# A change to a kernel

A Trainium2 kernel in raw Bass. Each change is traced through the code before it is run; then its result is given, and at the end why.

## The inputs

From the reference program:

~~~python
kernel_name = 'mk_macaron_d1_jaxref_r8_0dc3fc'
~~~

The reference program's inputs, by name, type and shape:

~~~text
L0_attn_hidden_states: float32 [16, 256, 128]
L0_attn_Wq: float32 [128, 128]
L0_attn_Wk: float32 [128, 128]
L0_attn_Wv: float32 [128, 128]
L0_attn_Wo: float32 [128, 128]
L0_ffn_gate_w: float32 [8, 128]
L0_ffn_expert_bias: float32 [8]
L0_ffn_w1: float32 [8, 128, 352]
L0_ffn_w2: float32 [8, 352, 128]
L0_ffn_w3: float32 [8, 128, 352]
~~~

## The kernel

This version passes the check below. Parts that the changes do not touch are left out, as marked.

~~~python
from contextlib import ExitStack
import concourse.bass as bass
import numpy as np
from concourse import mybir
P = 128
BATCH, SEQ, D = 16, 256, 128
HEADS, HD = 16, 8
PAIRS = HEADS // 2
EXPERTS, HIDDEN, TOP_K = 8, 352, 2
TILES = BATCH * SEQ // P
HALVES = 2
TH = TILES // HALVES
NB = BATCH // HALVES
NT = TOP_K * TH + EXPERTS - 1
NP = TOP_K * TH // 2
NS = EXPERTS - 1
NL = NP + NS
HC = -(-HIDDEN // P)
HT = HIDDEN - (HC - 1) * P
WROW = 2 * HIDDEN + HC * D
WRING = 4
# ... lines 22 to 31 stand in the diff
ROWS = 64
F32, BF16, I32 = mybir.dt.float32, mybir.dt.bfloat16, mybir.dt.int32
ALU, ACT, AX = mybir.AluOpType, mybir.ActivationFunctionType, mybir.AxisListType
C_ID, C_BEFORE, C_ONES = 0, P, 2 * P
# ... lines 36 to 39 left out
C_PART = C_SEG + EXPERTS * TH
C_TOK = C_PART + 1
C_IOTA = C_TOK + KT
C_END = C_IOTA + P
def constants():
    c = np.zeros((P, C_END), np.float32)
    c[:, C_ID:C_ID + P] = np.eye(P)
    c[:, C_BEFORE:C_BEFORE + P] = np.triu(np.ones((P, P)), 1)
    c[:, C_ONES:C_ONES + P] = 1
    c[:, C_REV:C_STEP] = EXPERTS - np.arange(EXPERTS)
    c[:, C_STEP:C_TILE] = P * np.arange(TH)
    c[:, C_TILE:C_TILE + NP] = np.arange(NP)
# ... lines 52 to 58 stand in the diff
    if value > 0:
        eng.wait_ge(sem, value)
def aside(sides, i):
    for side, ticks, settle in sides:
        advance(side, ticks, i)
        if i == settle:
            for _ in side:
                pass
def advance(side, ticks, i):
    for _ in range(ticks(i)):
        next(side, None)
def build(nc, x, xt, wq, wk, wv, wo, gate, bias, experts, consts, out):
    with ExitStack() as ctx:
        def sb(name, shape, dt=F32):
            return ctx.enter_context(nc.sbuf_tensor(name, shape, dt))
        def sem(name):
            return ctx.enter_context(nc.semaphore(name))
        X = sb("X", [P, TILES, D])
        CT = sb("CT", [P, C_END])
        WR = sb("WR", [P, WRING, WROW])
# ... lines 79 to 82 left out
        stats6 = sb("stats6", [P, TH, 6])
        mean, var, rstd, rough = ([sb(f"{n}{h}", [P, TH]) for h in range(HALVES)]
                                  for n in ("mean", "var", "rstd", "rough"))
        shift = [sb(f"shift{h}", [P, TH]) for h in range(HALVES)]
        amean, arstd = sb("amean", [P, TILES]), sb("arstd", [P, TILES])
        msum, mdiff, msq, rr = (sb(n, [P, TH]) for n in ("msum", "mdiff", "msq", "rr"))
        half_power = sb("half_power", [P, TH])
        xn = sb("xn", [P, TH, D])
# ... lines 91 to 100 left out
        coef = sb("coef", [P, TOP_K, TH])
# ... lines 102 to 108 left out
        passed = sb("passed", [P, NL, EXPERTS])
        slot_f = sb("slot_f", [P, TOP_K, TH])
        slot = [sb(f"slot{h}", [P, TOP_K, TH], I32) for h in range(HALVES)]
        expert_f = sb("expert_f", [P, NL])
        expert = [sb(f"expert{h}", [P, NL], I32) for h in range(HALVES)]
# ... lines 114 to 133 stand in the diff
        xa, xaT = sb("xa", [P, 2, D]), sb("xaT", [P, SEQ])
        split = sb("split", [P, 2, 3, SEQ], BF16)
        resid = sb("resid", [P, 2, SEQ])
        QS = [sb(f"QS{q}", [P, PAIRS, SEQ], BF16) for q in range(3)]
        KS = [sb(f"KS{q}", [P, PAIRS, SEQ], BF16) for q in range(3)]
# ... lines 139 to 148 left out
        PS = [banks[:, b, :] for b in range(8)]
        s_x = [sem(f"s_x{h}") for h in range(HALVES)]
        s_const = sem("s_const")
        s_wl = [sem(f"s_wl{r}") for r in range(WRING)]
        s_half = sem("s_half")
# ... lines 154 to 168 stand in the diff
        s_st = [sem(f"s_st{r}") for r in range(RING)]
        GC = 4
        s_gath = [[sem(f"s_gath{h}_{c}") for c in range(GC)] for h in range(HALVES)]
        s_comb = sem("s_comb")
        s_out = sem("s_out")
        s_xa, s_at, s_ate, s_qk, s_v, s_ve = (sem(n) for n in ("s_xa", "s_at", "s_ate", "s_qk", "s_v", "s_ve"))
        s_hi, s_res, s_mid, s_lo = (sem(n) for n in ("s_hi", "s_res", "s_mid", "s_lo"))
        s_wr = [sem(f"s_wr{q}") for q in range(2)]
        s_stack = [[sem(f"s_stack{q}_{c}") for c in range(2)] for q in range(3)]
        s_mrow = [sem(f"s_mrow{q}") for q in range(3)]
        s_s, s_max, s_nm, s_nmt, s_nmte = (sem(n) for n in ("s_s", "s_max", "s_nm", "s_nmt", "s_nmte"))
        s_sc, s_exp2, s_av, s_ove = (sem(n) for n in ("s_sc", "s_exp2", "s_av", "s_ove"))
        s_ot, s_on, s_ont, s_onte, s_proj, s_add = (sem(n) for n in ("s_ot", "s_on", "s_ont", "s_onte",
                                                                     "s_proj", "s_add"))
        s_wa, s_vzero = sem("s_wa"), sem("s_vzero")
        chain = [0]
        def link(eng, ins):
            chain[0] += 1
            ins.then_inc(s_dve, 1)
            eng.wait_ge(s_dve, chain[0])
        block = ctx.enter_context(nc.Block())
        def norm_stats(eng, h, tiles, mean):
            for t in range(0, TH, 4):
                for i in range(t, t + 4):
# ... lines 193 to 237 stand in the diff
            eng.wait_ge(s_lge, (1, 2, 2 + NB, 2 + BATCH)[g])
            over_e = lambda a: a.unsqueeze(2).to_broadcast([P, TH, EXPERTS])
            over_t = lambda a: a.unsqueeze(1).to_broadcast([P, TH, EXPERTS])
            rev = over_t(CT[:, C_REV:C_STEP])
            link(eng, eng.tensor_tensor(shifted[:], over_e(mean[h][:, :]), over_t(gsum), ALU.mult))
            half = raw[:, EXPERTS * (1 + h * TH):EXPERTS * (1 + (h + 1) * TH)].rearrange("p (t e) -> p t e", e=EXPERTS)
            link(eng, eng.tensor_tensor(shifted[:], half, shifted[:], ALU.subtract))
            yield
            link(eng, eng.tensor_tensor(logits[:], shifted[:], over_e(rstd[h][:, :]), ALU.mult))
# ... lines 247 to 253 stand in the diff
            link(eng, eng.reciprocal(total[:], total[:]))
            yield
            link(eng, eng.tensor_tensor(score[:], weight[:], over_e(total[:, :]), ALU.mult))
            link(eng, eng.tensor_tensor(biased[:], score[:], over_t(BIAS[:, :]), ALU.add))
# ... lines 258 to 270 left out
            link(eng, eng.tensor_tensor(taken[:].rearrange("p e t -> p t e"), chosen[:, 0], chosen[:, 1],
                                        ALU.add))
            eng.tensor_reduce(rowsum[:], taken[:], AX.X, ALU.add).then_inc(s_rowsum, 1)
            yield
            for k in range(TOP_K):
# ... lines 276 to 295 stand in the diff
            et = [P, EXPERTS, TH]
            link(eng, eng.tensor_tensor(over[:], counts.unsqueeze(2).to_broadcast(et),
                                        CT[:, C_STEP:C_TILE].unsqueeze(1).to_broadcast(et), ALU.is_gt))
            link(eng, eng.tensor_reduce(tiles_of[:], over[:], AX.X, ALU.add))
# ... lines 300 to 318 left out
            eng.scalar_tensor_tensor(limit[:], pairs_of[:], 2.0 * P, before, ALU.mult, ALU.subtract)\
               .then_inc(s_lgread, 1)
            eng.wait_ge(s_lgread, 2 * g + 1)
# ... lines 322 to 336 left out
            flat_slot = slot[h][:].rearrange("p k t -> p (k t)")
            eng.tensor_scalar(tile_of[:], flat_slot, 7, None, ALU.arith_shift_right).then_inc(s_slot, 1)
            eng.tensor_scalar(pos[:], flat_slot, P - 1, None, ALU.bitwise_and).then_inc(s_slot, 1)
            eng.wait_ge(s_slot, 2 * (g + 1))
# ... lines 341 to 362 stand in the diff
                link(eng, eng.tensor_tensor(passed[:, first:last, :],
                                            CT[:, C_TILE + first:C_TILE + last].unsqueeze(2).to_broadcast(ne),
                                            end[:, :].unsqueeze(1).to_broadcast(ne), ALU.is_ge))
            yield
# ... lines 367 to 383 stand in the diff
            flat = rows[:].rearrange("p k t d -> p (k t d)")
            if h == 0:
                eng.matmul(where[:, 0:EXPERTS], ones, GATE[:], start=True, stop=True)
            for i in range(TH):
                c = EXPERTS * (i + 1 - h)
                last = eng.matmul(where[:, c:c + EXPERTS], flat[:, (h * TH + i) * P:(h * TH + i + 1) * P], GATE[:],
# ... lines 390 to 396 stand in the diff
            wait(eng, s_lgread, 2 * g)
# ... lines 398 to 459 stand in the diff
                eng.wait_ge(s_lg, 2)
                for r in range(RING):
                    eng.wait_ge(s_st[r], stored((g + 1) * NL - 1 - (((g + 1) * NL - 1 - r) % RING)))
            if n % (KT // GC) == 0:
                wait(eng, s_comb, GC * (g - 1) + n * GC // KT + 1)
            eng.indirect_dma_start(rows[:, k, t, :], None, slots_out[h],
                                   bass.IndirectOffsetOnAxis(ap=slot[h][:, k, t:t + 1], axis=0))\
               .then_inc(s_gath[h][t * GC // TH], 16)
        def combine_part(eng, g, h, c):
            per = TH // GC
            eng.wait_ge(s_gath[h][c], 16 * TOP_K * per * (g // HALVES + 1))
            a, b = (rows[:, k, c * per:(c + 1) * per, :] for k in range(TOP_K))
            xc = X[:, h * TH + c * per:h * TH + (c + 1) * per, :]
            link(eng, eng.tensor_tensor(a, a, b, ALU.add))
            eng.scalar_tensor_tensor(xc, a, 0.5, xc, ALU.mult, ALU.add).then_inc(s_comb, 1)
# ... lines 475 to 478 left out
        def expert_sync(eng, first, last):
            lag = 2
            def weights(i):
                g, l, w, row = load_of(i)
# ... lines 483 to 485 left out
                wait(eng, s_y, i - WRING + 1)
                eng.dma_start(WR[:, i % WRING, :], experts[bass.ds(e, 1), :, :].squeeze(0))\
                   .then_inc(s_wl[i % WRING], 16)
            def rows_out(i):
                g, l, w, row = load_of(i)
# ... lines 491 to 494 left out
            for i in range(first, last + lag + 2):
                if i < last:
                    weights(i)
                if i - lag - 2 >= first:
                    rows_out(i - lag - 2)
# ... lines 500 to 506 stand in the diff
                done.then_inc(s_xt, 1)
            def up(i):
                g, l, w, row = load_of(i)
                n, x, r = w * P, xeT[:, i % 2, 0:w * P], i % WRING
                eng.wait_ge(s_wl[r], 16 * (i // WRING + 1))
                eng.wait_ge(s_xte, i + 1)
                wait(eng, s_act, i - 1)
                for c in range(HC - 1):
                    done = eng.matmul(PS[2 + 2 * (i % 2)][:, c * n:(c + 1) * n], WR[:, r, c * P:(c + 1) * P], x,
                                      start=True, stop=True)
                done.then_inc(s_u1, 1)
                wait(eng, s_hidtail, i)
                for k in range(2):
                    done = eng.matmul(PS[6][0:HT, k * n:(k + 1) * n],
                                      WR[:, r, (k + 1) * HIDDEN - HT:(k + 1) * HIDDEN], x, start=True, stop=True)
                done.then_inc(s_tail, 1)
                wait(eng, s_hid, i - 1)
                for c in range(HC - 1):
                    done = eng.matmul(PS[3 + 2 * (i % 2)][:, c * n:(c + 1) * n],
                                      WR[:, r, HIDDEN + c * P:HIDDEN + (c + 1) * P], x, start=True, stop=True)
                done.then_inc(s_u3, 1)
            def down(i):
                g, l, w, row = load_of(i)
                eng.wait_ge(s_hidtail, i + 1)
                eng.wait_ge(s_hid, i + 1)
                wait(eng, s_ye, i)
                for a in range(w):
                    for c in range(HC):
                        k = P if c < HC - 1 else HT
                        done = eng.matmul(PS[1][:, a * D:(a + 1) * D],
# ... lines 537 to 539 left out
                done.then_inc(s_y, 1)
# ... lines 541 to 549 left out
        def expert_scalar(eng, first, last, *sides):
            def turned(i):
                g, l, w, row = load_of(i)
                eng.wait_ge(s_xt, i + 1)
                wait(eng, s_u3, i - 1)
                eng.copy(xeT[:, i % 2, 0:w * P], PS[0][:, 0:w * P]).then_inc(s_xte, 1)
            turned(first)
            for i in range(first, last + 1):
                if i < last:
                    g, l, w, row = load_of(i)
                    n = w * P
                    eng.wait_ge(s_u1, i + 1)
                    wait(eng, s_hid, i - 1)
# ... lines 563 to 567 left out
                if i > first:
                    g, l, w, row = load_of(i - 1)
                    r = (i - 1) % RING
                    eng.wait_ge(s_y, i)
                    wait(eng, s_st[r], stored(i - 1 - RING))
# ... lines 573 to 589 stand in the diff
                wait(eng, s_y, i - 1)
                eng.tensor_tensor(hidT[0:HT, i % 2, 2 * n:3 * n], PS[6][0:HT, n:2 * n], act1[0:HT, i % 2, 2 * n:3 * n],
                                  ALU.mult).then_inc(s_hidtail, 1)
                eng.wait_ge(s_u3, i + 1)
                eng.wait_ge(s_act, i + 1)
                eng.tensor_tensor(hidT[:, i % 2, 0:2 * n], PS[3 + 2 * (i % 2)][:, 0:2 * n], act1[:, i % 2, 0:2 * n],
                                  ALU.mult).then_inc(s_hid, 1)
                aside(sides, i)
        scale = float(HD) ** -0.5
# ... lines 599 to 601 left out
        def attention_tensor(eng, side, ticks):
            for n in range(-3, BATCH + 1):
                ahead, nxt, now, done = (0 <= n + 3 < BATCH, 0 <= n + 1 < BATCH, 0 <= n < BATCH, 0 <= n - 1 < BATCH)
                for u in range(PAIRS):
# ... lines 606 to 619 left out
                    if ahead and u == 0:
                        m = n + 3
                        eng.wait_ge(s_xa, 2 * (m + 1))
                        wait(eng, s_ve, m)
                        wait(eng, s_nmte, n + 1)
# ... lines 625 to 727 left out
        def attention_scalar(eng, side, ticks):
            for n in range(-3, BATCH + 1):
                ahead, nxt, now, done = (0 <= n + 3 < BATCH, 0 <= n + 1 < BATCH, 0 <= n < BATCH, 0 <= n - 1 < BATCH)
                for u in range(PAIRS):
                    if now:
                        wait(eng, s_av, PAIRS // 2 * n + u // 2 - 1)
                        for k in range(2):
                            f = 2 * (PAIRS * n + u) + k
                            eng.wait_ge(s_sc, f + 1)
                            eng.activation(PT[:, u % 4, 1 - k].rearrange("p t n -> p (t n)"), PS[f % 3], ACT.Exp,
                                           scale=scale).then_inc(s_exp2, 1)
# ... lines 739 to 753 left out
                    if u == 2 and ahead:
# ... lines 755 to 758 left out
                        wait(eng, s_av, PAIRS // 2 * n)
# ... lines 760 to 763 left out
                    if u == 3 and nxt:
# ... lines 765 to 767 left out
                        eng.copy(nmT[:], PS[6][0:4 * PAIRS, :].bitcast(BF16)[:, 0:SEQ]).then_inc(s_nmte, 1)
                    if u == 6 and done:
                        eng.wait_ge(s_ont, n)
                        wait(eng, s_proj, n - 1)
# ... lines 772 to 777 left out
        def raw_read(eng, m):
            eng.wait_ge(s_lg, m + 3)
            c = EXPERTS * (1 + 2 * m)
            eng.copy(raw[:, c:c + 2 * EXPERTS], PS[6][:, SEQ:SEQ + 2 * EXPERTS]).then_inc(s_lge, 1)
        def read_values(eng, n, i):
            eng.wait_ge(s_av, PAIRS // 2 * n + 2 * (i + 1))
            wait(eng, s_ot, 2 * n)
            eng.copy(oT[:, 2 * i:2 * i + 2, :].rearrange("p c n -> p (c n)"), PS[5][:, :]).then_inc(s_ove, 1)
        def normed_pair(eng, n):
            wait(eng, s_at, n)
            for i in range(2):
# ... lines 789 to 795 stand in the diff
                for u in range(PAIRS):
                    if u == 2 and ahead:
                        eng.wait_ge(s_hi, n + 4)
                        eng.tensor_tensor(resid[:], PS[6][:, :].rearrange("p (s n) -> p s n", s=2),
                                          split[:, :, 0, :], ALU.subtract).then_inc(s_res, 1)
                    todo = maxima_of(n, u)
                    if todo is not None:
                        m, pair = todo
                        for e in range(2):
                            f = 2 * (PAIRS * m + pair) + e
                            eng.wait_ge(s_s, f + 1)
                            if pair == 0 and e == 0:
                                wait(eng, s_nm, m)
                            eng.tensor_reduce(mx[:, :, e, pair], PS[3 + e][:, :].rearrange("p (q n) -> p q n", q=2),
                                              AX.X, ALU.max).then_inc(s_max, 1)
                    if u == 2 and ahead:
                        eng.wait_ge(s_mid, n + 4)
                        eng.tensor_tensor(split[:, :, 2, :], resid[:], split[:, :, 1, :], ALU.subtract).then_inc(s_lo, 1)
                    if u == 2 and nxt:
                        eng.wait_ge(s_max, 2 * PAIRS * (n + 2))
                        wait(eng, s_nmt, n + 1)
# ... lines 817 to 819 left out
                        eng.scalar_tensor_tensor(n4[:, :, 1, :], m4, -1.0, n4[:, :, 0, :], ALU.mult,
                                                 ALU.subtract).then_inc(s_nm, 1)
                    if u in (4, 5) and done:
                        qt = u - 4
                        eng.wait_ge(s_ot, 2 * n - 1 + qt)
                        sums = PS[6][:, :].rearrange("p (a c) -> p a c", c=32)
                        link(eng, eng.reciprocal(rsum[:, qt, :], sums[:, :, HD]))
                        wait(eng, s_ont, n - 1)
                        eng.tensor_tensor(on[:, qt, :].rearrange("p (a d) -> p a d", d=HD), sums[:, :, 0:HD],
                                          rsum[:, qt, :].unsqueeze(2).to_broadcast([P, HEADS, HD]),
                                          ALU.mult).then_inc(s_on, 1)
                    if u == 6 and 0 <= n + 4 < BATCH:
                        normed_pair(eng, n + 4)
                    if u == 7 and done:
                        eng.wait_ge(s_proj, n)
# ... lines 835 to 841 stand in the diff
                    stack(eng, n + 2, 0)
                    stack(eng, n + 2, 1)
                if 0 <= n + 1 < BATCH:
                    m = n + 1
                    eng.wait_ge(s_nmte, m + 1)
                    for t in range(2):
                        eng.dma_start(QS[m % 3][STACK + t:STACK + t + ROWS + 1:ROWS],
                                      nmT[2 * PAIRS * t:2 * PAIRS * (t + 1), :]).then_inc(s_mrow[m % 3], 16)
                if n + 3 < BATCH:
# ... lines 851 to 856 left out
                    for s, reps in ((0, 2), (1, 3)):
                        parts = 6 // reps
                        eng.dma_start(flat[s, :, 0:6, :].rearrange("c (a b) n -> c a (b n)", a=reps),
                                      split[:, s, 0:parts, :].rearrange("c b n -> c (b n)").unsqueeze(1)
                                      .to_broadcast([P, reps, parts * SEQ])).then_inc(s_wr[w], 16)
                    eng.dma_start(flat[0, :, 6, :], split[:, 0, 0, :]).then_inc(s_wr[w], 16)
                    eng.dma_start(flat[1, :, 6, :], split[:, 1, 2, :]).then_inc(s_wr[w], 16)
        def stack(eng, m, c):
            q, w = m % 3, m % 2
            eng.wait_ge(s_wr[w], 64 * (m // 2 + 1))
            wait(eng, s_sc, 2 * (PAIRS * (m - 3) + 4 * (c + 1)))
            pairs = slice(4 * c, 4 * c + 4)
            for e in range(2):
                for side, dst in ((0, QS[q]), (1, KS[q])):
# ... lines 871 to 876 stand in the diff
            sp.dma_start(X[:, 0:TH, :], xv[:, 0:TH, :]).then_inc(s_x[0], 16)
            sp.dma_start(CT[:], consts).then_inc(s_const, 16)
            turned_x = rows[:].rearrange("p k t d -> p (k t d)")
# ... lines 880 to 882 left out
            sp.dma_start(BIAS[:], bias.partition_broadcast(P)).then_inc(s_const, 16)
            sp.dma_start(X[:, TH:TILES, :], xv[:, TH:TILES, :]).then_inc(s_x[1], 16)
# ... lines 885 to 891 left out
            for h in range(HALVES):
                for c in range(GC):
                    tiles = slice(h * TH + c * TH // GC, h * TH + (c + 1) * TH // GC)
                    sp.wait_ge(s_comb, GC * (HALVES + h) + c + 1)
                    sp.dma_start(ov[:, tiles, :], X[:, tiles, :]).then_inc(s_out, 16)
            sp.wait_ge(s_out, 16 * HALVES * GC)
        @block.gpsimd
        def _(pool):
            pool.memset(half_power[:], -0.5).then_inc(s_half, 1)
# ... lines 901 to 906 left out
            for q in range(4):
                pool.memset(V1[q][:, :, :, HD:32], 0.0).then_inc(s_vzero, 1)
            pool.wait_ge(s_vzero, 10)
# ... lines 910 to 954 stand in the diff
            act.copy(raw[:, 0:EXPERTS * (TH + 1)], PS[7][:, 0:EXPERTS * (TH + 1)]).then_inc(s_lge, 1)
            act.wait_ge(s_lg, 2)
            act.copy(raw[:, EXPERTS * (TH + 1):], PS[0][:, 0:EXPERTS * TH]).then_inc(s_lge, 1)
# ... lines 958 to 964 stand in the diff
            for _ in side:
                pass
            expert_scalar(act, HALVES * NL, 2 * HALVES * NL, (route_scalar(act, 3), early(2), 3 * NL - 2))
        @block.tensor
        def _(pe):
# ... lines 970 to 972 left out
            for _ in route_tensor(pe, 0):
                pass
            pe.wait_ge(s_lge, 2)
            expert_tensor(pe, 0, HALVES * NL, (route_tensor(pe, 1), early(0), NL - 2))
# ... lines 977 to 983 stand in the diff
            for _ in side:
                pass
            pe.wait_ge(s_exp2, 2 * PAIRS * BATCH)
            pe.wait_ge(s_ove, 2 * BATCH)
            pe.wait_ge(s_add, BATCH)
            pe.wait_ge(s_lge, BATCH + 2)
            expert_tensor(pe, HALVES * NL, 2 * HALVES * NL, (route_tensor(pe, 3), early(2), 3 * NL - 2))
        @block.vector
# ... lines 992 to 1021 stand in the diff
                pass
def chained(*programs):
    for p in programs:
        yield from p
def kernel(L0_attn_hidden_states, L0_attn_Wq, L0_attn_Wk, L0_attn_Wv, L0_attn_Wo, L0_ffn_gate_w,
# ... lines 1027 to 1034 left out
    def by_expert(w1, w2, w3):
# ... lines 1036 to 1039 left out
        for c in range(HC):
            part = w2[:, c * P:(c + 1) * P, :]
# ... lines 1042 to 1058 left out
~~~

## The check

Each version is built for the chip and then run in the instruction-level simulator with its race detector on. The run must end, and the outputs must be finite and agree with the reference within bounds. A version can fail by a data race, a semaphore race, a deadlock, NaN or inf, wrong values, a read of memory that it has not written, or a refusal by the build. The simulator fills memory that was never written with NaN and refuses most reads of bytes that still belong to an earlier tile. The race detector takes semaphore waits and drains, with what follows from them, as order. Queue order serves between TensorE's matmuls and transposes, except in the row-tile case below; on another engine it does not order a compute instruction's write after an earlier compute instruction's read, whatever the distance. It also counts as data races, when nothing orders them, two engines on one PSUM bank and 32-partition quadrant, reads included; two matmuls from different row tiles of one tiling mode into one bank and quadrant; and two Pool instructions in which different Q7 cores both read or both write the same 16 partitions, the cores being counted from each operand's start partition. A wait on an engine's compute instruction covers its earlier compute instructions. Most reads of SBUF or PSUM bytes last written under another tensor's name are refused, padding included.

## Change 1, to the kernel above

~~~diff
--- before.py
+++ after.py
@@ -22,10 +22,10 @@
 LN_EPS = 1e-5
 FAR = 1e30
 TWO_ONES = float(np.uint32(0x3F803F80).view(np.float32))
-SIDE = PAIRS * (NB + 1 - 2)
 RG = TH // 4
 RING = 4
-XR = 12
+XR = 16
+LEAD = 5
 KT = TOP_K * TH
 NTERM = 7
 STACK = HD * NTERM
@@ -52,7 +52,7 @@
     c[:, C_TILE + NP:C_SEG] = np.arange(NS)
     c[:, C_SEG:C_PART] = np.tile(np.arange(TH) > 0, EXPERTS)
     c[:, C_PART] = np.arange(P)
-    c[:, C_TOK:C_IOTA] = np.tile(P * (1 + np.arange(TH)), TOP_K)
+    c[:, C_TOK:C_IOTA] = P * (1 + np.arange(KT))
     c[:, C_IOTA:C_END] = np.arange(P)
     return c
 def wait(eng, sem, value):
@@ -114,20 +114,20 @@
         rows = sb("rows", [P, TOP_K, TH, D])
         pos, tile_of = sb("pos", [P, KT], I32), sb("tile_of", [P, KT], I32)
         posb, tileb = sb("posb", [P, KT], BF16), sb("tileb", [P, KT], BF16)
-        partb, rest = sb("partb", [P, 3, KT], BF16), sb("rest", [P, KT])
-        iota = sb("iota", [P, P], BF16)
-        hot = sb("hot", [P, KT, P], BF16)
-        there = sb("there", [P, KT, NT], BF16)
-        brow = sb("brow", [P, 5, KT, NT], BF16)
-        id_f, sum_f = sb("id_f", [P, NT]), sb("sum_f", [P, NT])
+        factor, offset = sb("factor", [P, TOP_K, TH]), sb("offset", [P, TOP_K, TH])
+        tokb = sb("tokb", [P, KT], BF16)
+        count = sb("count", [P, P, KT], BF16)
+        hot = sb("hot", [P, P, KT], BF16)
+        there = sb("there", [P, NT, KT], BF16)
+        brow = sb("brow", [P, 2, NT, KT], BF16)
+        id_f = sb("id_f", [P, NT])
         idx = [sb(f"idx{h}", [P, NT], I32) for h in range(HALVES)]
-        sc = [sb(f"sc{h}", [P, NT]) for h in range(HALVES)]
         xe = sb("xe", [P, XR, 2, D])
         xeT = sb("xeT", [P, 2, 2 * P])
         act1 = sb("act1", [P, 2, HC * 2 * P])
         hidT = sb("hidT", [P, 2, HC * 2 * P])
         ye = sb("ye", [P, RING, 2, D])
-        normed_rows = [nc.dram_tensor(f"normed_rows{h}", [TH * P, D], F32).ap() for h in range(HALVES)]
+        routed_rows = [nc.dram_tensor(f"routed_rows{h}", [TOP_K * TH * P, D], F32).ap() for h in range(HALVES)]
         slots_out = [nc.dram_tensor(f"slots_out{h}", [NT * P, D], F32).ap() for h in range(HALVES)]
         WQ, WK, WV, WO = (sb(n, [P, D]) for n in ("WQ", "WK", "WV", "WO"))
         identb = sb("identb", [P, P], BF16)
@@ -154,15 +154,15 @@
         s_dve = sem("s_dve")
         s_var, s_pow = sem("s_var"), sem("s_pow")
         s_xr, s_rt, s_rte, s_lg = sem("s_xr"), sem("s_rt"), sem("s_rte"), sem("s_lg")
-        s_lge, s_rstd = sem("s_lge"), sem("s_rstd")
+        s_lge = sem("s_lge")
         s_xtr = [sem(f"s_xtr{h}") for h in range(HALVES)]
         s_shift, s_exp = sem("s_shift"), sem("s_exp")
         s_rowsum, s_count = sem("s_rowsum"), sem("s_count")
         s_slot, s_expert, s_lgread = sem("s_slot"), sem("s_expert"), sem("s_lgread")
-        s_xn = [sem(f"s_xn{h}") for h in range(HALVES)]
+        s_coef = sem("s_coef")
+        s_xn = [sem(f"s_xn{c}") for c in range(RG)]
         s_hot, s_inv, s_idx = sem("s_hot"), sem("s_inv"), sem("s_idx")
         s_xe = [sem(f"s_xe{r}") for r in range(XR)]
-        s_scaled = sem("s_scaled")
         s_xt, s_xte, s_u1, s_tail, s_u3 = sem("s_xt"), sem("s_xte"), sem("s_u1"), sem("s_tail"), sem("s_u3")
         s_act, s_acttail, s_hid, s_hidtail = sem("s_act"), sem("s_acttail"), sem("s_hid"), sem("s_hidtail")
         s_y, s_ye = sem("s_y"), sem("s_ye")
@@ -193,45 +193,44 @@
                     chain[0] += 1
                     eng.bn_stats(stats6[:, i, :], tiles[:, i, :]).then_inc(s_dve, 1)
                 yield
-            yield from norm_sums(eng, h, mean)
-        def norm_sums(eng, h, mean):
+            yield from norm_sums(eng, h, slice(0, TH), mean)
+        def norm_sums(eng, h, t, mean):
             eng.wait_ge(s_dve, chain[0])
-            link(eng, eng.tensor_tensor(msum[:], stats6[:, :, 1], stats6[:, :, 4], ALU.add))
-            link(eng, eng.tensor_tensor(mdiff[:], stats6[:, :, 1], stats6[:, :, 4], ALU.subtract))
-            link(eng, eng.tensor_tensor(var[h][:], stats6[:, :, 2], stats6[:, :, 5], ALU.add))
-            yield
-            link(eng, eng.tensor_scalar(mean, msum[:], 0.5, None, ALU.mult))
-            link(eng, eng.scalar_tensor_tensor(msq[:], mdiff[:], 0.25, mdiff[:], ALU.mult, ALU.mult))
-            link(eng, eng.tensor_scalar(var[h][:], var[h][:], 1.0 / D, LN_EPS, ALU.mult, ALU.add))
-            eng.tensor_tensor(var[h][:], var[h][:], msq[:], ALU.add).then_inc(s_var, 1)
-            yield
-        def norm_root(eng, n, h, rstd, done=None):
+            link(eng, eng.tensor_tensor(msum[:, t], stats6[:, t, 1], stats6[:, t, 4], ALU.add))
+            link(eng, eng.tensor_tensor(mdiff[:, t], stats6[:, t, 1], stats6[:, t, 4], ALU.subtract))
+            link(eng, eng.tensor_tensor(var[h][:, t], stats6[:, t, 2], stats6[:, t, 5], ALU.add))
+            yield
+            link(eng, eng.tensor_scalar(mean, msum[:, t], 0.5, None, ALU.mult))
+            link(eng, eng.scalar_tensor_tensor(msq[:, t], mdiff[:, t], 0.25, mdiff[:, t], ALU.mult, ALU.mult))
+            link(eng, eng.tensor_scalar(var[h][:, t], var[h][:, t], 1.0 / D, LN_EPS, ALU.mult, ALU.add))
+            eng.tensor_tensor(var[h][:, t], var[h][:, t], msq[:, t], ALU.add).then_inc(s_var, 1)
+            yield
+        def norm_root(eng, n, h, t, rstd):
             yield
             eng.wait_ge(s_pow, n + 1)
-            link(eng, eng.tensor_tensor(rr[:], rough[h][:], rough[h][:], ALU.mult))
-            link(eng, eng.scalar_tensor_tensor(rr[:], rr[:], -0.5, var[h][:], ALU.mult, ALU.mult))
-            last = eng.scalar_tensor_tensor(rstd, rr[:], 1.5, rough[h][:], ALU.add, ALU.mult)
-            if done is None:
-                link(eng, last)
-            else:
-                last.then_inc(done, 1)
-                eng.wait_ge(done, (0, 1, 4, 5).index(n) + 1)
-            yield
-        def finish_half(eng, g, h, n):
-            for c in range(GC):
-                combine_part(eng, g, h, c)
-                yield
-                for i in range(c * TH // GC, (c + 1) * TH // GC):
-                    eng.wait_ge(s_comb, GC * g + c + 1)
+            link(eng, eng.tensor_tensor(rr[:, t], rough[h][:, t], rough[h][:, t], ALU.mult))
+            link(eng, eng.scalar_tensor_tensor(rr[:, t], rr[:, t], -0.5, var[h][:, t], ALU.mult, ALU.mult))
+            link(eng, eng.scalar_tensor_tensor(rstd, rr[:, t], 1.5, rough[h][:, t], ALU.add, ALU.mult))
+            yield
+        def finish_group(eng, q):
+            h, per = q // 2, TH // GC
+            for c in range(q % 2 * 2, q % 2 * 2 + 2):
+                combine_part(eng, h, h, c)
+                yield
+                for i in range(c * per, (c + 1) * per):
+                    eng.wait_ge(s_comb, GC * h + c + 1)
                     chain[0] += 1
                     eng.bn_stats(stats6[:, i, :], X[:, h * TH + i, :]).then_inc(s_dve, 1)
                 yield
-            tiles = slice(h * TH, (h + 1) * TH)
-            yield from norm_sums(eng, h, amean[:, tiles])
-            yield from norm_root(eng, n, h, arstd[:, tiles])
+            t = group(q)
+            tiles = slice(h * TH + t.start, h * TH + t.stop)
+            yield from norm_sums(eng, h, t, amean[:, tiles])
+            yield from norm_root(eng, 2 + q, h, t, arstd[:, tiles])
+        def group(q):
+            return slice(q % 2 * TH // 2, (q % 2 + 1) * TH // 2)
         def route_norm(eng, n, h):
             yield from norm_stats(eng, h, X[:, h * TH:(h + 1) * TH, :], mean[h][:])
-            yield from norm_root(eng, n, h, rstd[h][:], s_rstd)
+            yield from norm_root(eng, n, h, slice(0, TH), rstd[h][:])
             link(eng, eng.scalar_tensor_tensor(shift[h][:], mean[h][:], -1.0, rstd[h][:], ALU.mult, ALU.mult))
         def route_vector(eng, g, h):
             xh = X[:, h * TH:(h + 1) * TH, :]
@@ -247,7 +246,7 @@
             link(eng, eng.tensor_reduce(colmax[:], logits[:], AX.X, ALU.max))
             yield
             eng.tensor_tensor(shifted[:], logits[:], over_e(colmax[:, :]), ALU.subtract).then_inc(s_shift, 1)
-            for _ in range(10):
+            for _ in range(12):
                 yield
             eng.wait_ge(s_exp, g + 1)
             link(eng, eng.tensor_reduce(total[:], weight[:], AX.X, ALU.add))
@@ -276,20 +275,17 @@
                 link(eng, eng.tensor_tensor(picked[:, k], chosen[:, k], score[:], ALU.mult))
             yield
             link(eng, eng.tensor_reduce(coef[:], picked[:], AX.X, ALU.add))
+            over_k = lambda a: a[h][:].unsqueeze(1).to_broadcast([P, TOP_K, TH])
+            wait(eng, s_xr, KT * g)
+            eng.tensor_tensor(factor[:], coef[:], over_k(rstd), ALU.mult).then_inc(s_coef, 1)
+            eng.tensor_tensor(offset[:], coef[:], over_k(shift), ALU.mult).then_inc(s_coef, 1)
             yield
             flat = lambda a: a[:].rearrange("p e t -> p (e t)")
             link(eng, eng.tensor_tensor_scan(flat(upto), CT[:, C_SEG:C_PART], flat(taken), 0.0,
                                              ALU.mult, ALU.add))
             link(eng, eng.tensor_tensor(place[:], upto[:], taken[:], ALU.subtract))
             yield
-            flat_coef = coef[:].rearrange("p k t -> p (k t)")
-            link(eng, eng.tensor_copy(partb[:, 0], flat_coef))
-            link(eng, eng.tensor_tensor(rest[:], flat_coef, partb[:, 0], ALU.subtract))
-            link(eng, eng.tensor_copy(partb[:, 1], rest[:]))
-            yield
-            link(eng, eng.tensor_tensor(rest[:], rest[:], partb[:, 1], ALU.subtract))
-            link(eng, eng.tensor_copy(partb[:, 2], rest[:]))
-            for _ in range(7):
+            for _ in range(12):
                 yield
             eng.wait_ge(s_count, g + 1)
             before, counts = PS[7][:, 0:EXPERTS], PS[7][:, EXPERTS:2 * EXPERTS]
@@ -341,22 +337,17 @@
             link(eng, eng.tensor_copy(tileb[:], tile_of[:]))
             link(eng, eng.tensor_copy(posb[:], pos[:]))
             yield
-            link(eng, eng.tensor_tensor(there[:], tileb[:].unsqueeze(2).to_broadcast([P, KT, NT]),
-                                        iota[:, 0:NT].unsqueeze(1).to_broadcast([P, KT, NT]), ALU.is_equal))
-            yield
-            eng.tensor_tensor(brow[:, 0], there[:], CT[:, C_TOK:C_IOTA].unsqueeze(2).to_broadcast([P, KT, NT]),
-                              ALU.mult).then_inc(s_hot, 1)
+            nk = [P, NT, KT]
+            link(eng, eng.tensor_tensor(there[:], tileb[:].unsqueeze(1).to_broadcast(nk), count[:, 0:NT, :],
+                                        ALU.is_equal))
+            yield
+            eng.tensor_tensor(brow[:, 0], there[:], tokb[:].unsqueeze(1).to_broadcast(nk), ALU.mult).then_inc(s_hot, 1)
             eng.tensor_scalar(brow[:, 1], there[:], CT[:, C_PART:C_PART + 1], None, ALU.mult).then_inc(s_hot, 1)
             yield
-            for v in range(3):
-                eng.tensor_tensor(brow[:, 2 + v], there[:], partb[:, v].unsqueeze(2).to_broadcast([P, KT, NT]),
-                                  ALU.mult).then_inc(s_hot, 1)
-                yield
-            for c in range(4):
-                part = slice(c * KT // 4, (c + 1) * KT // 4)
-                shape = [P, KT // 4, P]
-                eng.tensor_tensor(hot[:, part, :], iota[:].unsqueeze(1).to_broadcast(shape),
-                                  posb[:, part].unsqueeze(2).to_broadcast(shape), ALU.is_equal).then_inc(s_hot, 1)
+            for c in range(2):
+                part = slice(c * P // 2, (c + 1) * P // 2)
+                eng.tensor_tensor(hot[:, part, :], posb[:].unsqueeze(1).to_broadcast([P, P // 2, KT]),
+                                  count[:, part, :], ALU.is_equal).then_inc(s_hot, 1)
                 yield
             for first, last, end in ((0, NP, last_pair), (NP, NL, last_single)):
                 ne = [P, last - first, EXPERTS]
@@ -367,17 +358,14 @@
             link(eng, eng.tensor_reduce(expert_f[:], passed[:], AX.X, ALU.add))
             link(eng, eng.tensor_scalar(expert_f[:], expert_f[:], float(EXPERTS - 1), None, ALU.min))
             eng.tensor_copy(expert[h][:], expert_f[:]).then_inc(s_expert, 1)
-            for _ in range(7):
+            for _ in range(18):
                 yield
             eng.wait_ge(s_inv, g + 1)
             ids = PS[7][:, 0:2 * NT].rearrange("p (v j) -> p j v", v=2)
-            link(eng, eng.tensor_reduce(id_f[:], ids, AX.X, ALU.add))
+            eng.tensor_reduce(id_f[:], ids, AX.X, ALU.add).then_inc(s_lgread, 1)
+            eng.wait_ge(s_lgread, 2 * (g + 1))
             link(eng, eng.tensor_scalar(id_f[:], id_f[:], -float(P), 0.0, ALU.add, ALU.max))
             eng.tensor_copy(idx[h][:], id_f[:]).then_inc(s_idx, 1)
-            yield
-            sums = PS[7][:, 2 * NT:5 * NT].rearrange("p (v j) -> p j v", v=3)
-            eng.tensor_reduce(sc[h][:], sums, AX.X, ALU.add).then_inc(s_lgread, 1)
-            eng.wait_ge(s_lgread, 2 * (g + 1))
             yield
         def raw_logits(eng, h, where):
             eng.wait_ge(s_xtr[h], 16)
@@ -390,7 +378,7 @@
                                   start=True, stop=True)
             last.then_inc(s_lg, 1)
         def route_tensor(eng, g):
-            for _ in range(36):
+            for _ in range(38):
                 yield
             eng.wait_ge(s_rowsum, g + 1)
             wait(eng, s_lge, min(g + 1, 2))
@@ -398,62 +386,68 @@
             eng.matmul(PS[7][:, 0:EXPERTS], CT[:, C_BEFORE:C_BEFORE + P], rowsum[:], start=True, stop=True)
             eng.matmul(PS[7][:, EXPERTS:2 * EXPERTS], ones, rowsum[:], start=True, stop=True)\
                .then_inc(s_count, 1)
-            for _ in range(24):
+            for _ in range(32):
                 yield
             eng.wait_ge(s_lgread, 2 * g + 1)
-            for c in range(4):
-                eng.wait_ge(s_hot, 9 * g + 6 + c)
-                for i in range(c * KT // 4, (c + 1) * KT // 4):
-                    last = eng.matmul(PS[7][:, 0:5 * NT], hot[:, i, :], brow[:, :, i, :],
-                                      start=i == 0, stop=i == KT - 1)
-                if c == 3:
+            eng.wait_ge(s_hot, 4 * (g + 1))
+            for i in range(KT):
+                last = eng.matmul(PS[7][:, 0:2 * NT].rearrange("p (v j) -> p v j", v=2), hot[:, :, i], brow[:, :, :, i],
+                                  start=i == 0, stop=i == KT - 1)
+                if i == KT - 1:
                     last.then_inc(s_inv, 1)
-                yield
+                if i % 8 == 7:
+                    yield
         def route_scalar(eng, g):
             for _ in range(16):
                 yield
             eng.wait_ge(s_shift, g + 1)
             eng.activation(weight[:], shifted[:], ACT.Exp).then_inc(s_exp, 1)
-            yield
+            for _ in range(22):
+                yield
             h = g % HALVES
-            if g:
-                eng.wait_ge(s_xn[(g - 1) % HALVES], 16 * RG * ((g - 1) // HALVES + 1))
-            for i in range(TH):
-                eng.activation(xn[:, i, :], X[:, h * TH + i, :], ACT.Identity, bias=shift[h][:, i:i + 1],
-                               scale=rstd[h][:, i:i + 1]).then_inc(s_xr, 1)
-                if i % 4 == 3:
-                    eng.wait_ge(s_xr, TH * g + i + 1)
-                    eng.dma_start(normed_rows[h].rearrange("(t p) d -> p t d", p=P)[:, i - 3:i + 1, :],
-                                  xn[:, i - 3:i + 1, :]).then_inc(s_xn[h], 16)
-                if i % 2 == 1:
-                    yield
-        def root_gpsimd(eng, n):
+            eng.wait_ge(s_coef, 2 * (g + 1))
+            for i in range(KT):
+                k, t = i // TH, i % TH
+                if t % 4 == 0:
+                    wait(eng, s_xn[t // 4], 16 * (TOP_K * g + k))
+                eng.activation(xn[:, t, :], X[:, h * TH + t, :], ACT.Identity, bias=offset[:, k, t:t + 1],
+                               scale=factor[:, k, t:t + 1]).then_inc(s_xr, 1)
+                if t % 4 == 3:
+                    eng.wait_ge(s_xr, KT * g + i + 1)
+                    eng.dma_start(routed_rows[h].rearrange("(t p) d -> p t d", p=P)[:, i - 3:i + 1, :],
+                                  xn[:, t - 3:t + 1, :]).then_inc(s_xn[t // 4], 16)
+                yield
+        def root_gpsimd(eng, n, h, t=slice(0, TH)):
             eng.wait_ge(s_var, n + 1)
-            eng.tensor_tensor(rough[n % 2][:], var[n % 2][:], half_power[:], ALU.pow).then_inc(s_pow, 1)
+            eng.tensor_tensor(rough[h][:, t], var[h][:, t], half_power[:, t], ALU.pow).then_inc(s_pow, 1)
         def load_of(i):
             g, j = i // NL, i % NL
             if j % 3 == 2:
                 return g, NP + j // 3, 1, (2 * NP + j // 3) * P
             l = j - (j + 1) // 3
             return g, l, 2, 2 * l * P
-        def tiles_until(i):
-            return sum(load_of(k)[2] for k in range(i + 1))
         def landed(i):
             return 16 * sum(load_of(k)[2] for k in range(i % XR, i + 1, XR))
         def stored(i):
             return 16 * sum(load_of(k)[2] for k in range(i % RING, i + 1, RING))
-        def gather_in(eng, g, j):
-            i, h = g * NL + j, g % HALVES
-            _, l, w, row = load_of(i)
-            if j == 0:
-                eng.wait_ge(s_idx, g + 1)
-                eng.wait_ge(s_xn[h], 16 * RG * (g // HALVES + 1))
-            wait(eng, s_xt, i - XR + 1)
-            for a in range(w):
-                tile = row // P + a
-                eng.indirect_dma_start(xe[:, i % XR, a, :], None, normed_rows[h],
-                                       bass.IndirectOffsetOnAxis(ap=idx[h][:, tile:tile + 1], axis=0))\
-                   .then_inc(s_xe[i % XR], 16)
+        def gathers_in(eng, g):
+            h = g % HALVES
+            eng.wait_ge(s_idx, g + 1)
+            for c in range(RG):
+                eng.wait_ge(s_xn[c], 16 * TOP_K * (g + 1))
+            for i in range(g * NL, (g + 1) * NL):
+                _, l, w, row = load_of(i)
+                wait(eng, s_xt, i - XR + 1)
+                for a in range(w):
+                    tile = row // P + a
+                    eng.indirect_dma_start(xe[:, i % XR, a, :], None, routed_rows[h],
+                                           bass.IndirectOffsetOnAxis(ap=idx[h][:, tile:tile + 1], axis=0))\
+                       .then_inc(s_xe[i % XR], 16)
+                    yield
+        def gathers_out(eng, g):
+            for n in range(KT):
+                gather_out(eng, g, n)
+                yield
         def gather_out(eng, g, n):
             h, t, k = g % HALVES, n // TOP_K, n % TOP_K
             if n == 0:
@@ -500,7 +494,7 @@
         def expert_tensor(eng, first, last, *sides):
             def turn(i):
                 g, l, w, row = load_of(i)
-                eng.wait_ge(s_scaled, tiles_until(i))
+                eng.wait_ge(s_xe[i % XR], landed(i))
                 wait(eng, s_xte, i)
                 for a in range(w):
                     done = eng.transpose(PS[0][:, a * P:(a + 1) * P], xe[:, i % XR, a, :], ident)
@@ -573,17 +567,7 @@
                     eng.copy(ye[:, r, 0:w, :].rearrange("p a d -> p (a d)"), PS[1][:, 0:w * D]).then_inc(s_ye, 1)
                 aside(sides, i)
         def expert_vector(eng, first, last, *sides):
-            def scaled(i):
-                g, l, w, row = load_of(i)
-                eng.wait_ge(s_xe[i % XR], landed(i))
-                for a in range(w):
-                    x, tile = xe[:, i % XR, a, :], row // P + a
-                    eng.tensor_scalar(x, x, sc[g % HALVES][:, tile:tile + 1], None, ALU.mult).then_inc(s_scaled, 1)
-            scaled(first)
-            scaled(first + 1)
             for i in range(first, last):
-                if i + 2 < last:
-                    scaled(i + 2)
                 g, l, w, row = load_of(i)
                 n = w * P
                 eng.wait_ge(s_acttail, i + 1)
@@ -789,7 +773,7 @@
                 t = 2 * n + i
                 eng.tensor_scalar(xa[:, i, :], X[:, t, :], amean[:, t:t + 1], arstd[:, t:t + 1],
                                   ALU.subtract, ALU.mult).then_inc(s_xa, 1)
-        def attention_vector(eng, side, ticks):
+        def attention_vector(eng, *sides):
             normed_pair(eng, 0)
             for n in range(-3, BATCH + 1):
                 ahead, nxt, now, done = (0 <= n + 3 < BATCH, 0 <= n + 1 < BATCH, 0 <= n < BATCH, 0 <= n - 1 < BATCH)
@@ -835,7 +819,7 @@
                         xb = X[:, 2 * n - 2:2 * n, :]
                         eng.tensor_tensor(xb, PS[6][:, 0:SEQ].rearrange("p (q n) -> p q n", q=2), xb,
                                           ALU.add).then_inc(s_add, 1)
-                    advance(side, ticks, PAIRS * n + u)
+                    aside(sides, PAIRS * n + u)
         def attention_sync(eng):
             for n in range(-3, BATCH):
                 if 0 <= n + 2 < BATCH:
@@ -871,6 +855,50 @@
                     eng.dma_start(dst[ROWS * e:ROWS * e + STACK, pairs, :],
                                   scratch[w, side, e, pairs].rearrange("r d t n -> (d t) r n"))\
                        .then_inc(s_stack[q][c], 16)
+        def expert_gpsimd(eng, g, ins):
+            first = g * NL
+            ins = chained(ins, gathers_in(eng, g + 1))
+            outs = gathers_out(eng, g)
+            if g == 0:
+                for _ in range(8):
+                    next(ins)
+            wanted = KT // 2 if g == 0 else KT
+            for i in range(first, first + 2 * NL):
+                wait(eng, s_xt, i + 1)
+                j = i - first
+                if j == 2:
+                    root_gpsimd(eng, (1, 7)[g // 2], 1)
+                next(ins, None)
+                if j < NL + 3 or i % 2 == 0 or wanted == 0:
+                    next(ins, None)
+                if j >= NL + 3:
+                    for _ in range(1 + (g > 0) * (i % 2)):
+                        if wanted:
+                            next(outs)
+                            wanted -= 1
+            for _ in ins:
+                pass
+            if g == 0:
+                root_gpsimd(eng, 2, 0, group(0))
+                for n in range(KT // 2, KT):
+                    wait(eng, s_max, n - KT // 2)
+                    next(outs)
+                root_gpsimd(eng, 3, 0, group(1))
+            else:
+                for _ in outs:
+                    pass
+                for _ in gathers_out(eng, g + 1):
+                    pass
+        def none(i):
+            return 0
+        def early(g):
+            return lambda i: 5 if g * NL <= i < (g + 1) * NL else 0
+        def late(g, ticks, *loads):
+            return lambda i: ticks * int(i - g * NL in loads)
+        def in_attention(i):
+            return 2 * int(i >= PAIRS * (NB + 1))
+        def from_step(first):
+            return lambda i: int(i >= first)
         @block.sync
         def _(sp):
             xv = x.rearrange("(t p) d -> p t d", p=P)
@@ -910,45 +938,20 @@
             for q in range(4):
                 pool.memset(V1[q][:, :, :, HD:HD + 1], 1.0).then_inc(s_vzero, 1)
             pool.wait_ge(s_vzero, 14)
-            root_gpsimd(pool, 0)
-            for g in (0, 2):
-                for j in range(NL):
-                    gather_in(pool, g, j)
-                    if g == 0 and j == 5:
-                        root_gpsimd(pool, 1)
-                    if g == 2 and j == XR - 1:
-                        root_gpsimd(pool, 5)
-                for j in range(XR + 2):
-                    gather_in(pool, g + 1, j)
-                n = 0
-                for j in range(XR + 2, NL):
-                    for _ in range(4):
-                        if n < KT:
-                            gather_out(pool, g, n)
-                            n += 1
-                    gather_in(pool, g + 1, j)
-                for n in range(n, KT):
-                    gather_out(pool, g, n)
-                if g == 0:
-                    root_gpsimd(pool, 2)
-                for n in range(KT):
-                    gather_out(pool, g + 1, n)
-                if g == 0:
-                    root_gpsimd(pool, 3)
-                    root_gpsimd(pool, 4)
-        def none(i):
-            return 0
-        def early(g):
-            return lambda i: 4 if g * NL <= i < (g + 1) * NL else 0
-        def late(g):
-            return lambda i: 2 * int(i - g * NL in (9, 13, 17, 21))
-        def in_attention(i):
-            if i < PAIRS * (NB + 1):
-                return int(i >= 2 * PAIRS)
-            return 2 if i >= 0 else 0
-        def idle(ticks):
-            for _ in range(ticks):
-                yield
+            root_gpsimd(pool, 0, 0)
+            expert_gpsimd(pool, 0, gathers_in(pool, 0))
+            outs = gathers_out(pool, 1)
+            for n in range(KT):
+                wait(pool, s_exp2, PAIRS * (n // (KT // 2)) * PAIRS + 2 * (n % (KT // 2)))
+                next(outs)
+                if n % (KT // 2) == KT // 2 - 1:
+                    root_gpsimd(pool, 4 + n // (KT // 2), 1, group(2 + n // (KT // 2)))
+            root_gpsimd(pool, 6, 0)
+            ins = gathers_in(pool, 2)
+            for n in range(2 * LEAD):
+                pool.wait_ge(s_exp2, min(2 * PAIRS * BATCH, 2 * PAIRS * (BATCH - 1) + 2 * n))
+                next(ins)
+            expert_gpsimd(pool, 2, ins)
         @block.scalar
         def _(act):
             act.wait_ge(s_lg, 1)
@@ -958,7 +961,7 @@
             for _ in route_scalar(act, 0):
                 pass
             expert_scalar(act, 0, HALVES * NL, (route_scalar(act, 1), early(0), NL - 2))
-            side = chained(idle(SIDE), route_scalar(act, 2))
+            side = route_scalar(act, 2)
             attention_scalar(act, side, in_attention)
             raw_turned(act, BATCH - 1)
             raw_read(act, BATCH - 1)
@@ -977,7 +980,7 @@
             pe.wait_ge(s_wa, 64)
             pe.wait_ge(s_vzero, 14)
             pe.wait_ge(s_ye, HALVES * NL)
-            side = chained(idle(SIDE), route_tensor(pe, 2))
+            side = route_tensor(pe, 2)
             attention_tensor(pe, side, in_attention)
             turn_raw(pe, BATCH - 1)
             gate_raw(pe, BATCH - 1)
@@ -992,30 +995,32 @@
         def _(dve):
             dve.wait_ge(s_const, 48)
             link(dve, dve.tensor_copy(identb[:], ident))
-            link(dve, dve.tensor_copy(iota[:], CT[:, C_IOTA:C_END]))
+            link(dve, dve.tensor_copy(tokb[:], CT[:, C_TOK:C_IOTA]))
+            link(dve, dve.tensor_copy(count[:], CT[:, C_IOTA:C_END].unsqueeze(2).to_broadcast([P, P, KT])))
             dve.wait_ge(s_x[0], 16)
             for _ in route_norm(dve, 0, 0):
                 pass
             for _ in route_vector(dve, 0, 0):
                 pass
             dve.wait_ge(s_x[1], 16)
-            done = finish_half(dve, 0, 0, 2)
+            done = finish_group(dve, 0)
             expert_vector(dve, 0, HALVES * NL,
                           (chained(route_norm(dve, 1, 1), route_vector(dve, 1, 1)), early(0), NL - 2),
-                          (done, late(1), -1))
+                          (done, late(1, 2, 15, 21, 22), -1))
             for _ in done:
                 pass
-            side = chained(finish_half(dve, 1, 1, 3),
-                           idle(SIDE - 2 * GC - 4), route_norm(dve, 4, 0),
-                           route_vector(dve, 2, 0))
-            attention_vector(dve, side, in_attention)
+            side = chained(route_norm(dve, 6, 0), route_vector(dve, 2, 0))
+            attention_vector(dve, (finish_group(dve, 1), from_step(-4), PAIRS),
+                             (finish_group(dve, 2), from_step(2 * PAIRS + 7), 4 * PAIRS),
+                             (finish_group(dve, 3), from_step(6 * PAIRS + 7), 8 * PAIRS),
+                             (side, in_attention, PAIRS * (BATCH + 1) - 1))
             for _ in side:
                 pass
             dve.wait_ge(s_add, BATCH)
             done = combine(dve, 2, 0)
             expert_vector(dve, HALVES * NL, 2 * HALVES * NL,
-                          (chained(route_norm(dve, 5, 1), route_vector(dve, 3, 1)), early(2), 3 * NL - 2),
-                          (done, late(3), -1))
+                          (chained(route_norm(dve, 7, 1), route_vector(dve, 3, 1)), early(2), 3 * NL - 2),
+                          (done, late(3, 1, 12, 17, 22), -1))
             for _ in done:
                 pass
             for _ in combine(dve, 3, 1):
~~~

### Trace

1. Hunks in order.
- Constants: SIDE goes, XR 12→16, LEAD=5; C_TOK becomes P*(1+k*16+t).
- Buffers: partb, rest, iota, sum_f and sc go; factor, offset, tokb, count arrive; hot/there/brow become token-innermost, brow has 2 planes; normed_rows becomes routed_rows with 4096 rows per half.
- Semaphores: s_rstd and s_scaled go, s_coef arrives, s_xn is per group of four tiles.
- Norms: sums and root take a tile slice; finish_half becomes finish_group(q).
- route_vector/tensor/scalar: new yields, 4 s_hot per g, 2*NT columns of PS[7], ACT writes KT scaled tiles.
- Pool: generators gathers_in/gathers_out and expert_gpsimd.
- expert_vector loses `scaled`; turn waits s_xe; attention_vector takes several sides.

2. Space. Added: count 8192, xe 4096, factor/offset 256, tokb 64. Removed: brow 7488, partb 192, rest 128, iota 256, sum_f/sc 468. Net is +4076 bytes. The printed large tensors (X 16384, WR 17408, rows 16384, xe 16384, QS+KS 24576, and so on) come to about 150 KiB; the hidden ones cannot be summed exactly. Against about 208 KiB nothing printed points to an overflow.

3. Is the index arithmetic right? ACT writes `routed_rows[h]...[:, i-3:i+1, :]` with i=k*16+t, so row = 128*i+p. tokb = 128*(1+i), at most 4096 and a small integer times 128, hence exact in bf16; C_PART ≤127 is exact too. Each slot has one match, so PSUM holds 128*(1+i) and p; subtracting 128 gives the row. An empty slot gives max(-128,0)=0, a written row. First i=0 row p, last i=31 row 3968+p, inside 4096. Layout: count[:, j, k]=j, hot[:, :, i] is [128,128], brow[:, :, :, i] is [128,2,39], output 78 columns viewed (v j), read back with the same view. Legal and matching.

4. Do values hold without `scaled`? Identity gives x*coef*rstd + coef*shift = coef*(x*rstd+shift), what the old scale produced before the experts. rstd is now linked and shift linked, so factor/offset read finished data.

5. Can factor/offset be overwritten under ACT? `wait(eng, s_xr, KT * g)`: g=1 waits 32, every g=0 activation. ACT waits s_coef 2(g+1). coef's next reduce follows many later DVE links, which cover these reads.

6. xn reuse: i=0 g=0 waits nothing; i=16 waits s_xn[0] 16; g=1 k=0 waits 32; g=3 k=1 waits 112. Each s_xn[c] has one DMA in flight, so no mixing. gathers_in waits 32*(g+1) on all four. All writers of routed_rows are covered.

7. s_hot: brow0, brow1, hot0, hot1 = 4; PE waits 4(g+1). DVE rewrites there/brow/hot only after waiting s_inv of the previous g. `tensor_reduce(id_f...)` increments s_lgread and waits 2(g+1); PE's next count matmul waits 2g. PS[7] is ordered.

8. Norm numbering. DVE order: 0, 1, then finish groups 2,3,4,5, then 6,7. Pool order: root(0,0), root(1,1) at j=2, 2 and 3 after the loop, 4 and 5 after gathers 15 and 31, 6, then 7 at j=2. Halves 0,1,0,0,1,1,0,1 agree. Slices via group() are 0:8, 8:16. The last var add has no link, but norm_root waits s_pow, which follows s_var.

9. Is arstd ready for normed_pair? Group 1 ticks from step -4: combine, stats, combine, stats, sums, sums, empty, root at step 3; normed_pair(4) comes at step 6. Group 2 runs 23..30, needed at 38; group 3 55..62, needed at 70. The settle step 8 for group 1 looks late, but the ticks already end at 3.

10. Gathers behind those. Group 1 needs n=16..31 of g=0: Pool waits s_max up to 15, and 16 are demanded by DVE itself at step -6. Group 2 at step 23 needs n<16 of g=1, s_exp2 ≤30, ACT step 14. n=16 waits 64 (step 31), n=31 waits 94 (step 46), before step 55. root 4 comes before the wait on 64, so the settle at 32 is served. `s_comb` for n=16, 24 needs 3, 4, made by group 1. No cycle.

11. Pool expert loop, g=0. 8 tiles ahead, two per load: at j=15 tile 39 goes and the next call blocks on s_idx 2. By then all 23 loads are issued; the route settles at load 21. The PE loop body is left out, so whether it turns load 23 before that cannot be read; the settle load is unchanged. At j=25, 60 tiles are out, load 35, needing s_xt 20 ≤ 26. Outs start at j=26, eight by j=33, DVE combines at j=38; sixteen by 41, combine at 44. For g=2 the outs come at 1.5 per load from j=26; combines at 35, 40, 45 need 8, 16, 24, present by about 31, 36, 42. The supply of ins stays ahead (about 64 against 47 at j=27).

12. Does root 1 stall? DVE blocks at the end of i=1 (tick 8) on s_pow 2; Pool wants s_xt 3. turn(2) needs s_xte 2 and at most hidden products of loads 0 and 1, which DVE issued before its aside. It resolves.

13. ACT blocks on s_coef 4 at tick 39, end of i=7; DVE must give coef by tick 40, or load 8 would wait on ACT. s_shift is DVE tick 11, s_exp wait tick 23; the lines between (258-270) are left out, leaving about 15 ticks for them. Rowsum plus two fits unless they hold very many yields. The s_count wait is 16 ticks after rowsum, at i≥8, while PE makes it at i=7.

14. Attention side: old idle plus finish_half took 56 ticks from step 16, so route_norm began at step 72; in_attention now begins at 72. X tiles 14,15 are added at step 71 and read by stats at step 73, through the same intervening waits. 128 ticks suffice; the settle at 135 depends only on sides that PE and ACT drain unaided, and root 6 precedes it.

15. xe reuse: load i waits s_xt i-15, so load i-16 has been transposed; turn waits landed(i), the full sum of that slot. With ten tiles preloaded for g=2 (loads 46..51), the slots' old loads are consumed. idx and slot rewrites follow consumed gathers.

16. Weighing: no fault was found. The riskiest new access is ACT's second write of xn and the reads of factor/offset, closed by `wait(eng, s_xn[t // 4], ...)` and `wait(eng, s_xr, KT * g)`. What remains is tick alignment through hidden lines (a deadlock) and the hidden space total. The forecast is a pass.

Verdict before the run: it passes the check (chance of passing: 80 in 100).

### Result

The version passed the check. It also gave the right result on a Trainium2 chip.

## Why change 1 passed

A near version deadlocked:

~~~text
DeadlockException: Deadlock detected!
simulate(): machine quiescent with 24 timeline(s) still parked — deadlock:
  Core 0: DVE waits for PL, PL waits for PE, PE waits for DVE.
  Core 0: DVE is stuck at I-13108 (TensorTensor, kernel.py:467): s_gath0_3 (Sem167) is 144 and must be >= 256. PL I-3094 (DMACopy, kernel.py:459) would add 16, but comes 1 instruction after I-3093, where PL is stuck; 6 more instructions would add to it.
  Core 0: PL is stuck at I-3093 (RegisterMove, just before kernel.py:459): s_xt (Sem149) is 89 and must be >= 90. PE I-10693 (Matmult, kernel.py:500) would add 1, but comes 5 instructions after I-10686, where PE is stuck; 2 more instructions would add to it.
[cut]
~~~

From that version to this one:

~~~diff
--- before.py
+++ after.py
@@ -894,6 +894,6 @@
         def early(g):
             return lambda i: 5 if g * NL <= i < (g + 1) * NL else 0
-        def late(g, *loads):
-            return lambda i: 2 * int(i - g * NL in loads)
+        def late(g, ticks, *loads):
+            return lambda i: ticks * int(i - g * NL in loads)
         def in_attention(i):
             return 2 * int(i >= PAIRS * (NB + 1))
@@ -1007,5 +1007,5 @@
             expert_vector(dve, 0, HALVES * NL,
                           (chained(route_norm(dve, 1, 1), route_vector(dve, 1, 1)), early(0), NL - 2),
-                          (done, late(1, 15, 21, 22), -1))
+                          (done, late(1, 2, 15, 21, 22), -1))
             for _ in done:
                 pass
@@ -1021,5 +1021,5 @@
             expert_vector(dve, HALVES * NL, 2 * HALVES * NL,
                           (chained(route_norm(dve, 7, 1), route_vector(dve, 3, 1)), early(2), 3 * NL - 2),
-                          (done, late(3, 12, 17, 22), -1))
+                          (done, late(3, 1, 12, 17, 22), -1))
             for _ in done:
                 pass
~~~

The place that deadlocked in the near version is `combine(dve, 2, 0)`, run beside the last expert loop, where DVE waits for gathers that Pool issues only as PE's `s_xt` advances.

With g=2 and first=46, Pool starts outs at i=72, with `1 + (g > 0) * (i % 2)` per load. Through i=88 that makes 9 + 16 = 25 gathers, which is 24 for parts 0–2 and one for part 3.

The near version took two ticks at loads 81, 86 and 91, so part 3 was probably asked for at 86 (the body of `combine` is not printed). It needs 16·2·4·2 = 256. The message shows exactly 128 + 16 = 144, with Pool parked on `s_xt` 90, which is `wait(eng, s_xt, i + 1)` at i=89. PE waited for DVE, closing the ring.

`late(3, 1, 12, 17, 22)` asks for parts 0, 1 and 2 at 81, 86 and 91, and the drain takes part 3. Gathers needed are 8, 16 and 24. At 86 the 25 already reached suffice. By i=83 there are 18, and by i=91 there are 30.

The rule comes from code and message: a wait placed in an ordered stream may need only work that its peer can issue without that stream's later instructions. The first half keeps `late(1, 2, 15, 21, 22)`. There the gathers of parts 0 and 1 are issued by i=33 and i=41, before the combines at 38 and 44.

The trace in hindsight. Step 11 decided it: it set the combines at 35, 40 and 45 against the 8, 16 and 24 gathers they need. Its "present by about 31, 36, 42" recounts to 31, 36 and 41, a harmless rounding. It compared load numbers only, and did not form the DVE–Pool–PE ring or show how far Pool can run while DVE waits; the near message supplies that. Steps 11 and 13 rested on left-out lines (the PE loop body, the middle of `route_vector`), and step 11 took one combine part per tick from an unprinted `combine`. Step 2 could not form the full space total. The pass settles the doubts about tick alignment and space for this version.

To carry over. When gathers and their consumer are interleaved by tick counts on different engines, count how many gathers the issuer can reach while the consumer is blocked, and compare that with the semaphore value each tick demands.
